# A change to a kernel

A Trainium2 kernel in raw Bass. Each change is traced through the code before it is run; then its result is given, and at the end why.

## The inputs

From the reference program:

~~~python
kernel_name = 'mk_seq_postln_d1_jaxref_r8_12b81b'
~~~

The reference program's inputs, by name, type and shape:

~~~text
L0_attn_x: float32 [16, 512, 128]
L0_attn_W1_q: float32 [64, 256]
L0_attn_W2_q: float32 [64, 256]
L0_attn_W1_k: float32 [64, 128]
L0_attn_W2_k: float32 [64, 128]
L0_attn_Wv: float32 [128, 128]
L0_attn_bv: float32 [128]
L0_attn_Wo: float32 [128, 128]
L0_attn_bo: float32 [128]
L0_ffn_Wg_s: float32 [256, 128]
L0_ffn_Wu_s: float32 [256, 128]
L0_ffn_Wd_s: float32 [128, 256]
L0_ffn_Wg: float32 [8, 256, 128]
L0_ffn_Wu: float32 [8, 256, 128]
L0_ffn_Wd: float32 [8, 128, 256]
L0_ffn_Wr: float32 [8, 128]
L0_ffn_rb: float32 [8]
~~~

## The kernel

This version passes the check below. Parts that the changes do not touch are left out, as marked.

~~~python
import concourse.bass as bass
from concourse import mybir
from contextlib import ExitStack
FP32 = mybir.dt.float32
FP16 = mybir.dt.float16
I32 = mybir.dt.int32
ALU = mybir.AluOpType
ACT = mybir.ActivationFunctionType
AX = mybir.AxisListType
P = 128
T = 512
NT = T // P
H = 16
DH = P // H
HP = H // 4
# ... lines 16 to 20 left out
NE = 8
# ... lines 22 to 26 left out
UNIT = 2 * P
CHUNK = 1024
NCHUNK = 5
# ... lines 30 to 48 left out
def block_program(nc, x, W1_q, W2_q, W1_k, W2_k, Wv, bv, Wo, bo, Wg_s, Wu_s, Wd_s, Wg, Wu, Wd, Wr, rb, out):
    NB = x.shape[0]
    ctx = ExitStack()
    with ctx:
# ... lines 53 to 85 left out
        qkT = sb1("qkT", [P, 2, HP, 2, T], FP16)
        probs = sb1("probs", [P, 2, NCHUNK, CHUNK])
        oT_raw = sb1("oT_raw", [P, HP, T])
# ... lines 89 to 96 left out
        x1 = sb1("x1", [P, 2, NT, P])
# ... lines 98 to 114 left out
        slot_i = sb1("slot_i", [P, 2, 2, NT], I32)
# ... lines 116 to 119 left out
        x1_dram = nc.dram_tensor("x1_scratch", (NB, T, P), FP32).ap()
# ... lines 121 to 123 left out
        S = [pb(f"S{i}", [P, CHUNK]) for i in range(2)]
        O = [pb(f"O{i}", [P, T]) for i in range(2)]
        W0 = pb("W0", [P, T])
        W1 = pb("W1", [P, T])
        W = [W0, W1]
# ... lines 129 to 133 left out
        feat_done = sem("feat_done"); featT_full = sem("featT_full"); featT_read = sem("featT_read")
        s_full = sem("s_full"); s_exp = sem("s_exp"); masked = sem("masked"); pv_done = sem("pv_done")
        o_read = sem("o_read")
# ... lines 137 to 140 left out
        x1_done = sem("x1_done"); x1_out = [sem("x1_out0"), sem("x1_out1")]
        dve_step = sem("dve_step"); pool_step = sem("pool_step")
        xres_done = sem("xres_done"); parted = sem("parted"); pad_done = sem("pad_done"); split_done = sem("split_done")
# ... lines 144 to 146 left out
        rows_ready = sem("rows_ready"); rows_out = [sem("rows_out0"), sem("rows_out1")]; mate_done = sem("mate_done"); bv_spread = sem("bv_spread")
        loads = [
            (w_nat[0:64, 0, :], W1_q[:, 0:P]), (w_nat[64:128, 0, :], W1_k),
            (w_nat[0:64, 1, :], W2_q[:, 0:P]), (w_nat[64:128, 1, :], W2_k),
            (w_nat[:, 2, :], Wv), (w_nat[0:64, 3, :], W1_q[:, P:2 * P]), (w_nat[64:128, 3, :], W2_q[:, P:2 * P]),
            (w_nat[:, 4, :], Wo),
            (bv_col[:, :], bv.rearrange("(p o) -> p o", o=1)),
# ... lines 154 to 163 stand in the diff
            body(NB - 1, 1, False, True)
        def routes(b):
            return not (isinstance(b, int) and b < 2)
        def products(dst, many, one):
            d = dst[:, :, :].rearrange("p (s h) l -> p s h l", s=2)
            q_many, k_many = (p12[:, many, s].rearrange("p t h c -> p (t h) c") for s in range(2))
# ... lines 170 to 175 left out
        block = block_scope.enter_context(nc.Block())
        @block.sync
        def _(sp):
            for dst, src in loads:
                sp.dma_start(dst, src).then_inc(wts_in, 16)
            for par in range(2):
# ... lines 182 to 204 stand in the diff
        def _(pool):
            steps = [0]
            def then_wait(ins):
                steps[0] += 1
                ins.then_inc(pool_step, 1)
                pool.wait_ge(pool_step, steps[0])
# ... lines 211 to 213 left out
            for m in (ident, ident16):
                pool.affine_select(out=m[:, :], in_=m[:, :], compare_op=ALU.not_equal, fill=1.0, base=0,
# ... lines 216 to 224 left out
            pool.iota(iota_i[:, :, :], pattern=[[0, NT], [1, NE]], base=-100, channel_multiplier=0)\
                .then_inc(consts, 1)
            pool.iota(place_i[:, :, :], pattern=[[NTOK, 2], [P, NT]], base=0, channel_multiplier=1).then_inc(consts, 1)
            pool.memset(ones16[:, :], 1.0).then_inc(consts, 1)
            pool.wait_ge(consts, 10)
            pool.affine_select(out=tri[:, :], in_=ones16[:, :], compare_op=ALU.is_gt, fill=0.0, base=0,
                               pattern=[[1, P]], channel_multiplier=-1).then_inc(consts, 1)
            for e in range(NE):
                pool.memset(next_slot[:, e:e + 1], float(e * CAP)).then_inc(consts, 1)
            pool.memset(pad_rows[:, :, 0:P + 1], 0.0).then_inc(pad_done, 1)
            pool.memset(pad_rows[:, :, P + 1:P + 2].bitcast(I32), 2 * NTOK).then_inc(pad_done, 1)
            pool.wait_ge(pad_done, 2)
# ... lines 237 to 246 stand in the diff
                            out_offset=bass.IndirectOffsetOnAxis(ap=slot_i[:, par, k, t:t + 1], axis=0),
                            bounds_check=TAIL - 1, oob_is_err=False).then_inc(rows_out[par], 16)
            def line_products(c):
                pool.wait_ge(proj_read, NT * (c + 1))
                pool.wait_ge(prodB_read, c)
                for dst, many, one in products(prodB, 0, 1):
                    pool.tensor_tensor(dst, many, one, ALU.mult).then_inc(prodB_done, 1)
# ... lines 254 to 261 stand in the diff
                        v = probs[:, g % 2, c, col:col + (n - 1) * step + P] if step == P or n == 1 else None
                        if v is None:
                            v = probs[:, g % 2, c, col:col + n * step].rearrange("p (n k) -> p n k", n=n)[:, :, 0:P]
                        else:
                            v = v.rearrange("p (n k) -> p n k", n=n)
                        pool.affine_select(out=v, in_=v, compare_op=ALU.is_ge, fill=0.0, base=0,
# ... lines 268 to 287 stand in the diff
        NPROD = 6
        @block.tensor
        def _(pe):
            pe.wait_ge(consts, CONSTS)
            pe.wait_ge(wts_in, 16 * len(loads))
            for j in range(5):
# ... lines 294 to 296 left out
            def transpose_x(c, par):
                pe.wait_ge(xin_in[par], 16 * (c // 2 + 1) if isinstance(c, int) else 16 * ((c - par) // 2 + 1))
                for t in range(NT):
                    mm = pe.transpose(W0[:, t * P:(t + 1) * P], x_in[:, par, t, :], ident[:, :])
                mm.then_inc(xT_full, 1)
# ... lines 302 to 313 left out
            def transpose_feat(c, g):
                w = W[(g + 1) % 2][:, :].bitcast(FP16).rearrange("p (s n) -> p s n", s=2)
                if g == 0:
                    pe.wait_ge(feat_done, c + 1)
                else:
                    pe.wait_ge(featT_read, HP * c + g - 1)
                for s in range(2):
                    for t in range(NT):
                        first = s * NT * H + t * H + 4 * g
                        mm = pe.transpose(w[:, s, t * P:(t + 1) * P],
                                          feat[:, first:first + 4, :].rearrange("p h f -> p (h f)"), ident16[:, :])
                mm.then_inc(featT_full, 1)
            MATES = len(BANK_MATE)
            mates = [0]
            def scores(b, par, g, chunks):
                if chunks[0] == 0:
                    mates[0] = 0
                for c in chunks:
                    n = NCHUNK * HP * b + NCHUNK * g + c
                    if not (isinstance(n, int) and n < 2):
                        pe.wait_ge(s_exp, n - 1)
                    if c == 0:
                        pe.wait_ge(featT_read, HP * b + g + 1)
                    for (j, kb), (cc, col) in PIECES.items():
                        if cc == c:
                            q = qkT[32 * j:32 * j + 32, par, g, 0, kb * P:T]
                            k = qkT[32 * j:32 * j + 32, par, g, 1, kb * P:(kb + 1) * P]
                            if (j, kb) in BANK_MATE:
                                mates[0] += 1
                                pe.wait_ge(mate_done, MATES * (HP * b + g) + mates[0])
                            mm = pe.matmul(S[(g + c) % 2][:, col:col + T - kb * P], k, q, start=True, stop=True)
# ... lines 345 to 362 stand in the diff
                        pe.wait_ge(rank_read, c)
                    pe.wait_ge(o_read, HP * (c + 1))
                    if after:
                        pe.wait_ge(proj_read, NT * (c + 3))
                    else:
                        pe.wait_ge(y_read, c)
                elif t > 1:
                    pe.wait_ge(outT_read, NT * c + t - 1)
                for g in range(HP):
                    mm = pe.transpose(W[(t + 1) % 2][:, g * P:(g + 1) * P], oT_raw[:, g, t * P:(t + 1) * P], ident[:, :])
                mm.then_inc(outT_full, 1)
            def transpose_o(c):
                pe.wait_ge(outT_read, NT * (c + 1))
                for t in range(NT):
                    mm = pe.transpose(W0[:, t * P:(t + 1) * P], o_tok[:, t, :], ident[:, :])
                mm.then_inc(oT_full, 1)
            def project_out(c):
                pe.wait_ge(oT_read, c + 1)
                for t in range(NT):
                    mm = pe.matmul(W0[:, t * P:(t + 1) * P], oT[:, t * P:(t + 1) * P], w_oT[:, :], start=True, stop=True)
                mm.then_inc(y_full, 1)
# ... lines 384 to 392 left out
            for g in range(HP):
                transpose_feat(0, g)
            def transpose_x1(c, par):
                pe.wait_ge(split_done, c + 1)
                pe.wait_ge(rank_read, c + 1)
                if not (isinstance(c, int) and c == NB - 1):
# ... lines 399 to 401 left out
                for s in range(2):
                    for t in range(NT):
                        mm = pe.transpose(w[:, s, t * P:(t + 1) * P], halves[:, t, s * P:(s + 1) * P], ident16[:, :])
                mm.then_inc(x1T_full, 1)
            def router(c, par):
                pe.wait_ge(x1T_read, c + 1)
                for t in range(NT):
                    for n, (a, w) in enumerate(((0, 0), (0, 1), (1, 0))):
                        mm = pe.matmul(W1[:, t * NE:(t + 1) * NE], x1T[:, par, a, t * P:(t + 1) * P], wr_T[:, w, :],
                                       start=(n == 0), stop=(n == 2))
                mm.then_inc(logit_full, 1)
            def ranks(c):
                pe.wait_ge(picks_done, c + 1)
                pe.matmul(W1[:, 0:NT * NE], tri[:, :], picks[:, :, :].rearrange("p t e -> p (t e)"), start=True,
                          stop=False, skip_group_check=True)
                for t in range(NT):
                    n = NT - t
                    src = spread(picks[:, t:t + 1, :], 1, n)
                    mm = pe.matmul(W1[:, (t + 1) * NE:(NT + 1) * NE].rearrange("p (n e) -> p n e", n=n), ones16[:, :],
# ... lines 421 to 461 stand in the diff
                    if not first:
# ... lines 463 to 476 stand in the diff
            project_out(NB - 1)
            for c in (NB - 2, NB - 1):
                transpose_x1(c, c % 2)
                router(c, c % 2)
                ranks(c)
        @block.scalar
        def _(act):
            def copy_projection(c, par, t):
                act.wait_ge(proj_full, NT * c + t + 1)
                if t == 0:
                    act.wait_ge(prodB_done, NPROD * c)
                    act.wait_ge(prodB_read, c)
                    if not (isinstance(c, int) and c < 2):
                        act.wait_ge(pv_done, HP * (c - 1))
# ... lines 491 to 494 left out
            def exps(b, g, chunks):
                for c in chunks:
                    n = HP * b + g
                    act.wait_ge(s_full, NCHUNK * n + c + 1)
                    if c == 0 and not (isinstance(n, int) and n < 2):
                        act.wait_ge(pv_done, n - 1)
                    act.activation(probs[:, g % 2, c, :], S[(g + c) % 2][:, :], ACT.Exp,
                                   scale=-SCALE / SPLIT_UP ** 2).then_inc(s_exp, 1)
            def copy_out(b, g):
                act.wait_ge(pv_done, HP * b + g + 1)
                if g == 0:
                    act.wait_ge(outT_full, NT * b)
                act.copy(oT_raw[:, g, :], O[g % 2][:, :]).then_inc(o_read, 1)
# ... lines 508 to 517 left out
            def load_x(c, par):
                act.wait_ge(xres_done, c - 1) if not (isinstance(c, int) and c < 2) else None
                act.dma_start(x_in[:, par], x[bass.ds(c, 1)].rearrange("a (t p) d -> p (a t) d", p=P))\
                    .then_inc(xin_in[par], 16)
            load_x(0, 0)
            load_x(1, 1)
            for t in range(NT):
                copy_projection(0, 0, t)
            def body(b, par, first, last):
                if not first and not last:
                    load_x(b + 1, 1 - par)
# ... lines 529 to 559 stand in the diff
            copy_oT(NB - 1)
            for c in (NB - 2, NB - 1):
                copy_x1T(c, c % 2)
                tanh_logits(c)
        @block.vector
        def _(dve):
            base, count = [0], [0]
            def chain(ins):
                ins.then_inc(dve_step, 1)
                count[0] += 1
                dve.wait_ge(dve_step, base[0] + count[0])
# ... lines 571 to 604 left out
            def lines_a(c):
                dve.wait_ge(proj_read, NT * (c + 1))
                for dst, many, one in products(prodA, 1, 0):
                    ins = dve.tensor_tensor(dst, many, one, ALU.mult)
                chain(ins)
                dve.wait_ge(prodB_done, NPROD * (c + 1))
                chain(dve.tensor_tensor(prodA[:, :, :], prodA[:, :, :], prodB[:, :, :], ALU.subtract))
                ins = dve.tensor_tensor(prodB[:, :, :], prodA[:, :, :], prodA[:, :, :], ALU.mult)
                chain(ins)
                chain(dve.tensor_reduce(nrm[:, :], prodB[:, :, :], AX.X, ALU.add))
# ... lines 615 to 626 left out
            def lines_c(c):
# ... lines 628 to 630 left out
                dve.wait_ge(featT_full, HP * c)
# ... lines 632 to 639 left out
            def copy_feat(c, par, g):
                dve.wait_ge(featT_full, HP * c + g + 1)
                dve.tensor_copy(qkT[:, par, g, :, :].rearrange("p s n -> p (s n)"),
                                W[(g + 1) % 2][:, :].bitcast(FP16)).then_inc(featT_read, 1)
# ... lines 644 to 650 left out
            def residual(c, par):
# ... lines 652 to 659 left out
                dve.sem_inc(parted, 1)
# ... lines 661 to 664 left out
            def norm_out(c, par):
                dve.wait_ge(rstd_done, c + 1)
                dve.wait_ge(x1_out[par], 16 * ((c - par) // 2) + 16)
                for t in range(NT):
                    ins = dve.tensor_scalar(x1[:, par, t, :], ysum[:, t, :], meanvar[:, t, 0:1], rstd[:, t:t + 1],
                                            ALU.subtract, ALU.mult)
                ins.then_inc(x1_done, 1)
            def split(c, par):
                dve.wait_ge(x1_done, c + 1)
                dve.wait_ge(rows_out[par], 2 * NT * 16 * ((c - par) // 2) + 16)
                h = xrow[:, par, :, 0, 0:P].bitcast(FP16)
                chain(dve.tensor_scalar(h[:, :, 0:P], x1[:, par, :, :], UP, None, ALU.mult))
# ... lines 677 to 687 stand in the diff
                for k, src in enumerate((prob, rest)):
                    if k:
                        chain(dve.scalar_tensor_tensor(out=rest, in0=one[:, 0], scalar=-4.0, in1=prob, op0=ALU.mult,
                                                       op1=ALU.add))
                    chain(dve.tensor_reduce(rmax[:, k, :], src, AX.X, ALU.max))
                    chain(dve.tensor_tensor(eq, src, per_expert(rmax[:, k, :]), ALU.is_equal))
                    chain(dve.tensor_tensor(cand, eq, iota_e[:, :, :], ALU.mult))
                    chain(dve.tensor_reduce(rmin[:, :], cand, AX.X, ALU.min))
                    chain(dve.tensor_tensor(one[:, k], cand, per_expert(rmin[:, :]), ALU.is_equal))
                dve.tensor_tensor(picks[:, :, :], one[:, 0], one[:, 1], ALU.add).then_inc(picks_done, 1)
                tail = xrow[:, par].rearrange("p t k w -> p k t w")
                dve.tensor_scalar(tail[:, :, :, P], rmax[:, :, :], 1.0 / (UP * H_UP), None, ALU.mult)
                chain(dve.tensor_copy(tail[:, :, :, P + 1].bitcast(I32), place_i[:, :, :]))
                dve.tensor_scalar(place_i[:, :, :], place_i[:, :, :], T, None, ALU.add)
            def per_expert(v):
                return spread(v.rearrange("p (t o) -> p t o", o=1), 2, NE)
            def slots(c, par):
                dve.wait_ge(rank_full, c + 1)
                slot = rt["slot"][:, :, :]
                chain(dve.tensor_tensor(slot, W1[:, 0:NT * NE].rearrange("p (t e) -> p t e", t=NT),
                                        spread(next_slot[:, :].rearrange("p (o e) -> p o e", o=1), 1, NT), ALU.add))
                dve.tensor_tensor(next_slot[:, :], next_slot[:, :], W1[:, NT * NE:(NT + 1) * NE], ALU.add)\
                    .then_inc(rank_read, 1)
                for k in range(2):
                    ins = dve.tensor_tensor(oneslot[:, k], one[:, k], slot, ALU.mult)
                chain(ins)
                chain(dve.tensor_reduce(slot_f[:, :, :], oneslot[:, :, :, :], AX.X, ALU.add))
                dve.tensor_copy(slot_i[:, par], slot_f[:, :, :]).then_inc(rows_ready, 1)
            def add_bias(c, par):
                dve.wait_ge(xT_full, c + 1)
                dve.tensor_tensor(xres[:, par, :, :], x_in[:, par, :, :],
                                  spread(bo_bc[:, :].rearrange("p (o n) -> p o n", o=1), 1, NT), ALU.add)\
                    .then_inc(xres_done, 1)
            copy_xT(0)
            lines_a(0)
            lines_b(0)
            lines_c(0)
            for g in range(HP):
                copy_feat(0, 0, g)
            add_bias(0, 0)
            def body(b, par, first, last):
# ... lines 729 to 779 stand in the diff
        NSH = NTOK // UNIT
        NRT = 2 * NTOK // UNIT + NE
        NRING = 4
        phase2 = ctx.enter_context(ExitStack())
        def sb2(name, shape, dt=FP32):
            return phase2.enter_context(nc.sbuf_tensor(name, shape, dt))
# ... lines 786 to 836 left out
        def over_units(eng, body):
# ... lines 838 to 840 left out
            with eng.Fori(1, NSH // R) as i:
# ... lines 842 to 845 left out
            with eng.Fori(1, NRT // R) as i:
# ... lines 847 to 851 left out
        def _(sp):
            for e in range(NX):
                for k in range(3):
                    sp.dma_start(w_raw[:, e, 2 * k:2 * k + 2, :], w_src[e][k]).then_inc(w2_in[e], 16)
            def body(u, n, r, i, shared):
                if shared:
                    if not isinstance(i, int):
                        sp.wait_ge(acc_done, n - NRING + 1)
                    half = r % 2
                    b = (n - half) // 2
                    sp.dma_start(xT_sh[:, r], x1T_dram[bass.ds(b, 1), :, :, half * UNIT:(half + 1) * UNIT]
                                 .rearrange("a p s n -> p (a s) n")).then_inc(sh_in[r], 16)
                    sp.dma_start(x1_in[:, r], x1_dram[bass.ds(b, 1), half * UNIT:(half + 1) * UNIT, :]
                                 .rearrange("o (a p) d -> p (o a) d", p=P)).then_inc(sh_in[r], 16)
                    return
                if isinstance(u, int) and u == NSH:
                    sp.wait_ge(slot_end_done, 1)
                    for e in range(NE):
                        at = sp.value_load(slot_end[0:1, e:e + 1], min_val=e * CAP, max_val=e * CAP + NTOK)
                        sp.dma_start(rows_dram[bass.ds(at, UNIT)].rearrange("(a p) w -> p a w", p=P), pad_rows[:, :, :])\
                            .then_inc(pads_out, 16)
                    sp.wait_ge(pads_out, 16 * NE)
                    sp.wait_ge(table_done, 1)
                if not isinstance(i, int):
                    sp.wait_ge(z_out[r], 2 * 16 * i)
                at = sp.value_load(unit_row[0:1, bass.ds(n, 1)], min_val=0, max_val=TAIL)
                sp.dma_start(rows[:, r], rows_dram[bass.ds(at, UNIT)].rearrange("(a p) w -> p a w", p=P))\
                    .then_inc(rt_in[r], 16)
            over_units(sp, body)
            for r in range(NRING):
                sp.wait_ge(z_out[r], 2 * 16 * (NRT // NRING))
            def load_z(b, par):
                for k in range(2):
                    sp.dma_start(z[:, par, k], z_dram[bass.ds(b * T + k * NTOK, T)].rearrange("(t p) d -> p t d", p=P))\
# ... lines 886 to 888 left out
            def finish(b, par, more):
                sp.wait_ge(res_done, b + 1)
                sp.dma_start(out[bass.ds(b, 1)].rearrange("a (t p) d -> p (a t) d", p=P), res[:, par])\
                    .then_inc(res_out[par], 16)
                if more:
                    sp.wait_ge(zsum_done, b + 1)
                    load_z(b + 2, par)
            with sp.Fori(0, NB // 2 - 1) as i:
# ... lines 897 to 900 left out
            for par in range(2):
                sp.wait_ge(res_out[par], 16 * NB // 2)
        @block2.gpsimd
        def _(pool):
            pool.iota(unit_i[:, :], pattern=[[1, NRT]], base=0, channel_multiplier=0).then_inc(consts2, 1)
            def body(u, n, r, i, shared):
                if shared:
                    return
                pool.wait_ge(y_ready, n + 1)
                pool.sem_inc(parted, 1)
                for a in range(2):
                    pool.indirect_dma_start(
                        out=z_dram, in_=y[:, r, a, :], in_offset=None,
                        out_offset=bass.IndirectOffsetOnAxis(ap=rows[:, r, a, P + 1:P + 2].bitcast(I32), axis=0),
                        bounds_check=2 * NTOK - 1, oob_is_err=False).then_inc(z_out[r], 16)
            for u in range(NRING):
                body(NSH + u, u, u, 0, False)
            with pool.Fori(1, NRT // NRING) as i:
                for r in range(NRING):
                    body(NSH + NRING * i + r, NRING * i + r, r, i, False)
            def finish(b, par, i):
                pool.wait_ge(z_in[par], 32 * (i + 1))
                if not isinstance(i, int):
# ... lines 924 to 929 left out
            with pool.Fori(1, NB // 2) as i:
# ... lines 931 to 933 left out
        def _(pe):
            for e in range(NX):
                pe.wait_ge(w2_in[e], 48)
                for h, (a, n) in enumerate(((0, 4), (4, 2))):
                    if e:
                        pe.wait_ge(w2T_lo, 2 * e + h - 1)
                    for k in range(n):
                        mm = pe.transpose(W[h][:, k * P:(k + 1) * P], w_raw[:, e, a + k, :], ident[:, :])
                    mm.then_inc(w2T_full, 1)
            pe.wait_ge(w2T_lo, 2 * NX)
            def gate_up(u, r, xT, e):
                if not (isinstance(u, int) and u < 2):
                    pe.wait_ge(hid_done, u - 1)
                for k in range(4):
                    for n, (a, w) in enumerate(((0, 0), (1, 0), (0, 1))):
                        mm = pe.matmul(S[r % 2][:, k * UNIT:(k + 1) * UNIT], weights(e, w, k), xT[:, a, :],
                                       start=(n == 0), stop=(n == 2))
                mm.then_inc(gu_full, 1)
            def weights(e, w, k):
                if isinstance(e, int):
                    return w_T[:, e, w, k, :]
                return w_T[:, bass.ds(e, 1), w, k, :].rearrange("p o n -> p (o n)")
            def down(u, r, e, shared):
                pe.wait_ge(lo_done, u + 1)
                if isinstance(u, int) and u < NSH + 2:
# ... lines 959 to 965 left out
                for a in range(2):
                    n = 0
                    for k in range(2):
                        for h, w in ((0, 0), (0, 1), (1, 0)):
                            mm = pe.matmul(O[par][:, a * P:(a + 1) * P],
# ... lines 971 to 973 left out
                mm.then_inc(down_full, 1)
            def transposes(n, r, i):
                pe.wait_ge(rt_in[r], 16 * (i + 1))
                if not (isinstance(n, int) and n < 2):
                    pe.wait_ge(xT2_read, n - 1)
                w = W[r % 2][:, 0:UNIT].bitcast(FP16).rearrange("p (s m) -> p s m", s=2)
                for s in range(2):
                    for a in range(2):
                        src = rows[:, r, a, s * P // 2:(s + 1) * P // 2].bitcast(FP16)
                        mm = pe.transpose(w[:, s, a * P:(a + 1) * P], src, ident16[:, :])
                mm.then_inc(xT2_full, 1)
            def body(u, n, r, i, shared):
                first = isinstance(n, int) and n == 0
                if shared:
                    pe.wait_ge(sh_in[r], 32 * (i + 1))
                    gate_up(u, r, xT_sh[:, r], 0)
                    if not first:
                        down(u - 1, r - 1, 0, True)
                    return
                if first:
                    pe.wait_ge(table_done, 1)
                    transposes(0, 0, 0)
                    down(u - 1, r - 1, 0, True)
                expert = pe.value_load(unit_expert[0:1, bass.ds(n, 1)], min_val=1, max_val=NE)
                pe.wait_ge(xT2_read, n + 1)
                gate_up(u, r, xT_rt[:, r % 2], expert)
                if not first:
                    before = pe.value_load(unit_expert[0:1, bass.ds(n - 1, 1)], min_val=1, max_val=NE)
                    down(u - 1, r - 1, before, False)
                if not (isinstance(n, int) and n == NRT - 1):
                    nxt = (r + 1) % NRING
                    transposes(n + 1, nxt, i if nxt else i + 1)
# ... lines 1006 to 1008 left out
            with pe.Fori(1, NSH // R) as i:
# ... lines 1010 to 1013 left out
            with pe.Fori(1, NRT // R - 1) as i:
# ... lines 1015 to 1019 left out
            last = pe.value_load(unit_expert[0:1, NRT - 1:NRT], min_val=1, max_val=NE)
            down(NSH + NRT - 1, R - 1, last, False)
        @block2.scalar
        def _(act):
# ... lines 1024 to 1035 left out
            def body(u, n, r, i, shared):
                act.wait_ge(gu_full, u + 1)
                if not (isinstance(u, int) and u < 2):
                    act.wait_ge(hid_done, u - 1)
                act.activation(th[:, r % 2, :], S[r % 2][:, 0:2 * UNIT], ACT.Tanh, scale=0.5 / UP ** 2)\
                    .then_inc(gate_tanh, 1)
                if not shared and not (isinstance(n, int) and n == 0):
                    send(n - 1, (r - 1) % NRING, i if r else i - 1)
                act.wait_ge(hid_done, u + 1)
                if not (isinstance(u, int) and u < 2):
                    act.wait_ge(down_full, u - 1)
                act.copy(hid16[:, r % 2, 0, :], hid[:, r % 2, :]).then_inc(hi_done, 1)
            over_units(act, body)
            send(NRT - 1, NRING - 1, NRT // NRING - 1)
            def finish(b, par, i):
                act.wait_ge(shift_done, b + 1)
                if not isinstance(i, int):
# ... lines 1053 to 1059 left out
            with act.Fori(1, NB // 2) as i:
# ... lines 1061 to 1063 left out
        def _(dve):
            count = [0]
            base = [0]
            def chain(ins):
                ins.then_inc(step2, 1)
                count[0] += 1
                dve.wait_ge(step2, base[0] + count[0])
# ... lines 1071 to 1101 left out
            def copy_xT(n, r):
                dve.wait_ge(xT2_full, n + 1)
                if not (isinstance(n, int) and n < 2):
# ... lines 1105 to 1107 left out
            def add_shared(n, r):
                dve.wait_ge(down_full, n + 1)
                dst = acc[:, bass.ds(2 * n, 2), :] if not isinstance(n, int) else acc[:, 2 * n:2 * n + 2, :]
# ... lines 1111 to 1113 left out
            def body(u, n, r, i, shared):
                par = r % 2
                first = isinstance(n, int) and n == 0
                dve.wait_ge(gate_tanh, u + 1)
                if not (isinstance(u, int) and u < 2):
# ... lines 1119 to 1125 left out
                if shared and not first:
                    add_shared(n - 1, r - 1 if r else NRING - 1)
                if not shared:
                    if first:
                        add_shared(NSH - 1, NRING - 1)
                    if not (isinstance(n, int) and n == NRT - 1):
# ... lines 1132 to 1139 left out
            with dve.Fori(1, NSH // R) as i:
# ... lines 1141 to 1145 left out
            with dve.Fori(1, NRT // R - 1) as i:
# ... lines 1147 to 1152 left out
            def finish(b, par, i):
                base[0], count[0] = at + PER2 * b, 0
                dve.wait_ge(zsum_done, b + 1)
                if not isinstance(i, int):
                    dve.wait_ge(res_done, b - 1)
                src = acc[:, NT * b:NT * (b + 1), :] if isinstance(b, int) else acc[:, bass.ds(NT * b, NT), :]
# ... lines 1159 to 1163 left out
                dve.sem_inc(parted, 1)
# ... lines 1165 to 1175 left out
            with dve.Fori(1, NB // 2) as i:
# ... lines 1177 to 1195 left out
~~~

## The check

Each version is built for the chip and then run in the instruction-level simulator with its race detector on. The run must end, and the outputs must be finite and agree with the reference within bounds. A version can fail by a data race, a semaphore race, a deadlock, NaN or inf, wrong values, a read of memory that it has not written, or a refusal by the build. The simulator fills memory that was never written with NaN and refuses most reads of bytes that still belong to an earlier tile. The race detector takes semaphore waits and drains, with what follows from them, as order. Queue order serves between TensorE's matmuls and transposes, except in the row-tile case below; on another engine it does not order a compute instruction's write after an earlier compute instruction's read, whatever the distance. It also counts as data races, when nothing orders them, two engines on one PSUM bank and 32-partition quadrant, reads included; two matmuls from different row tiles of one tiling mode into one bank and quadrant; and two Pool instructions in which different Q7 cores both read or both write the same 16 partitions, the cores being counted from each operand's start partition. A wait on an engine's compute instruction covers its earlier compute instructions. Most reads of SBUF or PSUM bytes last written under another tensor's name are refused, padding included.

## Change 1, to the kernel above

~~~diff
--- before.py
+++ after.py
@@ -154,10 +154,12 @@
             (bo_bc[:, :], bo.partition_broadcast(P)), (wr_raw[:, :], Wr), (rb_bc[:, :], rb.partition_broadcast(P)),
         ]
         CONSTS = 11 + NE
+        PEEL = 4
         def over_batches(eng, body):
             body(0, 0, True, False)
-            body(1, 1, False, False)
-            with eng.Fori(1, NB // 2 - 1) as i:
+            for b in range(1, PEEL):
+                body(b, b % 2, False, False)
+            with eng.Fori(PEEL // 2, NB // 2 - 1) as i:
                 body(2 * i, 0, False, False)
                 body(2 * i + 1, 1, False, False)
             body(NB - 2, 0, False, False)
@@ -182,23 +184,23 @@
                 sp.sem_inc(x1_out[par], 16)
                 sp.sem_inc(x1T_out[par], 16)
             def body(b, par, first, last):
-                if not first:
-                    sp.wait_ge(x1_done, b)
-                    sp.dma_start(x1_dram[bass.ds(b - 1, 1)].rearrange("a (t p) d -> p (a t) d", p=P), x1[:, 1 - par])\
-                        .then_inc(x1_out[1 - par], 16)
                 if routes(b):
+                    store_x1(b - 2, par)
                     store_x1T(b - 2, par)
+            def store_x1(c, par):
+                sp.wait_ge(x1_done, c + 1)
+                sp.dma_start(x1_dram[bass.ds(c, 1)].rearrange("a (t p) d -> p (a t) d", p=P), x1[:, par])\
+                    .then_inc(x1_out[par], 16)
             def store_x1T(c, par):
                 sp.wait_ge(x1T_read, c + 1)
                 sp.dma_start(x1T_dram[bass.ds(c, 1)].rearrange("a p s n -> p (a s) n"), x1T[:, par])\
                     .then_inc(x1T_out[par], 16)
             over_batches(sp, body)
-            store_x1T(NB - 2, 0)
-            store_x1T(NB - 1, 1)
+            for c in (NB - 2, NB - 1):
+                store_x1(c, c % 2)
+                store_x1T(c, c % 2)
             for par in range(2):
                 sp.wait_ge(x1T_out[par], 16 * NB // 2 + 16)
-            sp.wait_ge(x1_done, NB)
-            sp.dma_start(x1_dram[NB - 1].rearrange("(t p) d -> p t d", p=P), x1[:, 1]).then_inc(x1_out[1], 16)
             for par in range(2):
                 sp.wait_ge(x1_out[par], 16 * NB // 2 + 16)
         @block.gpsimd
@@ -237,10 +239,11 @@
             for par in range(2):
                 pool.dma_start(rows_dram[TAIL + par * P:TAIL + (par + 1) * P], pad_rows[:, par, :])\
                     .then_inc(rows_out[par], 16)
-            def dispatch(c, par):
-                pool.wait_ge(rows_ready, c + 1)
-                pool.sem_inc(parted, 1)
-                for t in range(NT):
+            def dispatch(c, par, tiles):
+                if tiles[0] == 0:
+                    pool.wait_ge(rows_ready, c + 1)
+                    pool.sem_inc(parted, 1)
+                for t in tiles:
                     for k in range(2):
                         pool.indirect_dma_start(
                             out=rows_dram, in_=xrow[:, par, t, k, :], in_offset=None,
@@ -254,8 +257,8 @@
             def inv_std(c):
                 pool.wait_ge(var_done, c + 1)
                 pool.tensor_tensor(rstd[:, :], vareps[:, :], minus_half[:, :], ALU.pow).then_inc(rstd_done, 1)
-            def mask(b, g):
-                for c in range(NCHUNK):
+            def mask(b, g, chunks=range(NCHUNK)):
+                for c in chunks:
                     pool.wait_ge(s_exp, NCHUNK * HP * b + NCHUNK * g + c + 1)
                     pool.sem_inc(parted, 1)
                     for col, n, step in SQUARES[c]:
@@ -268,20 +271,31 @@
                                            pattern=[[0, n], [1, P]], channel_multiplier=-1).then_inc(masked, 1)
             line_products(0)
             def body(b, par, first, last):
+                sends = not (isinstance(b, int) and b < 3)
                 mask(b, 0)
-                mask(b, 1)
+                if sends:
+                    dispatch(b - 3, 1 - par, (0,))
+                mask(b, 1, (0, 1))
                 if not last:
                     line_products(b + 1)
-                mask(b, 2)
+                mask(b, 1, (2, 3, 4))
+                if sends:
+                    dispatch(b - 3, 1 - par, (1,))
+                mask(b, 2, (0, 1))
+                if sends:
+                    dispatch(b - 3, 1 - par, (2,))
+                mask(b, 2, (2, 3, 4))
+                mask(b, 3, (0, 1))
+                if sends:
+                    dispatch(b - 3, 1 - par, (3,))
+                mask(b, 3, (2, 3, 4))
                 if not first:
                     inv_std(b - 1)
-                mask(b, 3)
-                if routes(b):
-                    dispatch(b - 2, par)
             over_batches(pool, body)
+            dispatch(NB - 3, 1, range(NT))
             inv_std(NB - 1)
-            dispatch(NB - 2, 0)
-            dispatch(NB - 1, 1)
+            dispatch(NB - 2, 0, range(NT))
+            dispatch(NB - 1, 1, range(NT))
             for par in range(2):
                 pool.wait_ge(rows_out[par], 2 * NT * 16 * NB // 2 + 16)
         NMASK = sum(len(v) for v in SQUARES.values())
@@ -345,18 +359,20 @@
                             if (j, kb) in BANK_MATE.values():
                                 mm.then_inc(mate_done, 1)
                     mm.then_inc(s_full, 1)
-            def weigh(b, par, g):
-                pe.wait_ge(masked, NMASK * (HP * b + g + 1))
+            def weigh(b, par, g, blocks):
                 n = HP * b + g
-                if not (isinstance(n, int) and n < 2):
-                    pe.wait_ge(o_read, n - 1)
-                for kb in range(NT):
+                if blocks[0] == 0:
+                    pe.wait_ge(masked, NMASK * (n + 1))
+                    if not (isinstance(n, int) and n < 2):
+                        pe.wait_ge(o_read, n - 1)
+                for kb in blocks:
                     for j in range(4):
                         c, col = PIECES[(j, kb)]
                         mm = pe.matmul(O[g % 2][32 * j:32 * j + 32, kb * P:T], v_aug[:, par, kb, 4 * g + j, :],
                                        probs[:, g % 2, c, col:col + T - kb * P], start=(kb == 0), stop=(kb == NT - 1),
                                        skip_group_check=True)
-                mm.then_inc(pv_done, 1)
+                if blocks[-1] == NT - 1:
+                    mm.then_inc(pv_done, 1)
             def transpose_out(c, t, after):
                 if t == 0:
                     if isinstance(c, int) and c == NB - 1:
@@ -421,41 +437,62 @@
                                    src, start=False, stop=(t == NT - 1), skip_group_check=True)
                 mm.then_inc(rank_full, 1)
             def body(b, par, first, last):
-                scores(b, par, 0, (0, 1))
+                def logits(g, c):
+                    scores(b, par, g, (c,))
+                logits(0, 0)
                 if not first:
-                    weigh(b - 1, 1 - par, 3)
-                pe.wait_ge(featT_read, HP * (b + 1))
+                    weigh(b - 1, 1 - par, 3, (0,))
+                logits(0, 1)
+                if not first:
+                    weigh(b - 1, 1 - par, 3, (1, 2, 3))
+                if not last:
+                    pe.wait_ge(featT_read, HP * (b + 1))
+                    transpose_x(b + 1, 1 - par)
+                logits(0, 2)
                 if routes(b):
                     pe.wait_ge(rank_read, b - 1)
                 if not last:
-                    transpose_x(b + 1, 1 - par)
-                scores(b, par, 0, (2, 3, 4))
-                if not last:
                     project(b + 1, 0)
+                logits(0, 3)
+                if not last:
                     project(b + 1, 1)
-                scores(b, par, 1, (0, 1))
-                weigh(b, par, 0)
-                scores(b, par, 1, (2, 3, 4))
+                logits(0, 4)
                 if not last:
                     project(b + 1, 2)
+                logits(1, 0)
+                weigh(b, par, 0, (0,))
+                logits(1, 1)
+                weigh(b, par, 0, (1, 2, 3))
+                if not last:
                     project(b + 1, 3)
+                logits(1, 2)
                 if not first:
-                    for t in range(NT):
-                        transpose_out(b - 1, t, not last)
-                scores(b, par, 2, (0, 1))
-                weigh(b, par, 1)
-                scores(b, par, 2, (2, 3, 4))
+                    transpose_out(b - 1, 0, not last)
+                    transpose_out(b - 1, 1, not last)
+                logits(1, 3)
+                if not first:
+                    transpose_out(b - 1, 2, not last)
+                    transpose_out(b - 1, 3, not last)
+                logits(1, 4)
                 if routes(b):
                     transpose_x1(b - 2, par)
+                logits(2, 0)
+                weigh(b, par, 1, (0,))
+                logits(2, 1)
+                weigh(b, par, 1, (1, 2, 3))
+                logits(2, 2)
                 if not first:
                     transpose_o(b - 1)
-                scores(b, par, 3, (0, 1))
-                weigh(b, par, 2)
+                logits(2, 3)
                 if routes(b):
                     router(b - 2, par)
                 if not first:
                     project_out(b - 1)
-                scores(b, par, 3, (2, 3, 4))
+                logits(2, 4)
+                logits(3, 0)
+                weigh(b, par, 2, (0,))
+                logits(3, 1)
+                weigh(b, par, 2, (1, 2, 3))
                 if routes(b):
                     pe.wait_ge(logit_read, b - 1)
                 if not last:
@@ -463,14 +500,18 @@
                         pe.wait_ge(y_read, b)
                     else:
                         pe.wait_ge(proj_read, 2 * NT)
-                    for g in range(HP):
+                for g in range(3):
+                    if not last:
                         transpose_feat(b + 1, g)
+                    logits(3, 2 + g)
+                if not last:
+                    transpose_feat(b + 1, 3)
                 if routes(b):
                     if not last:
                         pe.wait_ge(featT_read, HP * (b + 1) + 3)
                     ranks(b - 2)
             over_batches(pe, body)
-            weigh(NB - 1, 1, 3)
+            weigh(NB - 1, 1, 3, (0, 1, 2, 3))
             for t in range(NT):
                 transpose_out(NB - 1, t, False)
             transpose_o(NB - 1)
@@ -529,31 +570,33 @@
                 exps(b, 0, (0, 1, 2))
                 if not first:
                     copy_out(b - 1, 3)
-                exps(b, 0, (3, 4))
+                exps(b, 0, (3,))
                 if not last:
                     copy_projection(b + 1, 1 - par, 0)
+                exps(b, 0, (4,))
+                if not last:
                     copy_projection(b + 1, 1 - par, 1)
-                exps(b, 1, (0, 1, 2))
-                if first:
-                    copy_out(b, 0)
-                exps(b, 1, (3, 4))
+                exps(b, 1, (0,))
                 if not last:
                     copy_projection(b + 1, 1 - par, 2)
+                exps(b, 1, (1,))
+                if not last:
                     copy_projection(b + 1, 1 - par, 3)
-                exps(b, 2, (0,))
-                if not first:
-                    copy_out(b, 0)
-                exps(b, 2, (1, 2))
-                copy_out(b, 1)
-                exps(b, 2, (3, 4))
+                exps(b, 1, (2, 3))
+                copy_out(b, 0)
+                exps(b, 1, (4,))
                 if routes(b):
                     copy_x1T(b - 2, par)
+                exps(b, 2, (0, 1, 2))
+                copy_out(b, 1)
                 if not first:
                     copy_oT(b - 1)
-                exps(b, 3, (0, 1, 2))
-                copy_out(b, 2)
+                exps(b, 2, (3, 4))
+                exps(b, 3, (0, 1))
                 if routes(b):
                     tanh_logits(b - 2)
+                exps(b, 3, (2,))
+                copy_out(b, 2)
                 exps(b, 3, (3, 4))
             over_batches(act, body)
             copy_out(NB - 1, 3)
@@ -677,11 +720,12 @@
                 chain(dve.scalar_tensor_tensor(out=h[:, :, P:2 * P], in0=x1[:, par, :, :], scalar=UP,
                                                in1=h[:, :, 0:P], op0=ALU.mult, op1=ALU.subtract))
                 dve.tensor_copy(xrow[:, par, :, 1, 0:P], xrow[:, par, :, 0, 0:P]).then_inc(split_done, 1)
-            def choose(c, par):
+            def read_logits(c):
                 dve.wait_ge(logit_full, c + 1)
                 dve.scalar_tensor_tensor(out=rt["logit"][:, :, :], in0=W1[:, 0:NT * NE].rearrange("p (t e) -> p t e", t=NT),
                                          scalar=1.0 / UP ** 2, in1=rb4[:, :, :], op0=ALU.mult, op1=ALU.add)\
                     .then_inc(logit_read, 1)
+            def choose(c, par):
                 dve.wait_ge(tanh_done, c + 1)
                 prob, eq, cand, rest = (rt[n][:, :, :] for n in ("prob", "eq", "cand", "rest"))
                 chain(dve.tensor_scalar(prob, prob, 0.5, 0.5, ALU.mult, ALU.add))
@@ -729,51 +773,62 @@
                 count[0] = 0
                 if not last:
                     copy_xT(b + 1)
+                if routes(b):
+                    norm_out(b - 2, par)
+                    split(b - 2, par)
+                if not last:
+                    lines_a(b + 1)
                 if not first:
                     for t in range(NT):
                         normalise(b - 1, t)
                 if not last:
-                    lines_a(b + 1)
                     lines_b(b + 1)
                     lines_c(b + 1)
                 if routes(b):
-                    choose(b - 2, par)
+                    read_logits(b - 2)
                 if not first:
                     residual(b - 1, 1 - par)
                 if not last:
-                    for g in range(HP):
-                        copy_feat(b + 1, 1 - par, g)
+                    copy_feat(b + 1, 1 - par, 0)
+                    copy_feat(b + 1, 1 - par, 1)
+                if routes(b):
+                    choose(b - 2, par)
+                if not last:
+                    copy_feat(b + 1, 1 - par, 2)
+                    copy_feat(b + 1, 1 - par, 3)
+                    add_bias(b + 1, 1 - par)
                 if routes(b):
                     slots(b - 2, par)
-                if not first:
-                    norm_out(b - 1, 1 - par)
-                    split(b - 1, 1 - par)
-                if not last:
-                    add_bias(b + 1, 1 - par)
                 base[0] = base[0] + count[0]
             per = 4 + (4 + 12 + 2) + 2 + 2 + 13 + 3
             base[0] = count[0]
             body(0, 0, True, False)
-            body(1, 1, False, False)
+            for b in range(1, PEEL):
+                body(b, b % 2, False, False)
             start = base[0]
-            with dve.Fori(1, NB // 2 - 1) as i:
-                base[0] = start + (i - 1) * (2 * per)
+            with dve.Fori(PEEL // 2, NB // 2 - 1) as i:
+                base[0] = start + (i - PEEL // 2) * (2 * per)
                 body(2 * i, 0, False, False)
                 assert count[0] == per, count[0]
                 body(2 * i + 1, 1, False, False)
                 assert count[0] == per
-            base[0] = start + (NB // 2 - 2) * 2 * per
+            base[0] = start + (NB // 2 - 1 - PEEL // 2) * 2 * per
             body(NB - 2, 0, False, False)
             body(NB - 1, 1, False, True)
             count[0] = 0
             for t in range(NT):
                 normalise(NB - 1, t)
+            norm_out(NB - 2, 0)
+            split(NB - 2, 0)
             residual(NB - 1, 1)
+            read_logits(NB - 2)
+            choose(NB - 2, 0)
             norm_out(NB - 1, 1)
             split(NB - 1, 1)
-            for c in (NB - 2, NB - 1):
-                choose(c, c % 2)
-                slots(c, c % 2)
+            slots(NB - 2, 0)
+            read_logits(NB - 1)
+            choose(NB - 1, 1)
+            slots(NB - 1, 1)
         block_scope.close()
         phase1.close()
         NX = NE + 1
~~~

### Trace

1. Hunks, in order.
 - `over_batches`: peels b=0..3, and the loop then starts at i=2.
 - SP: `store_x1(b-2)` replaces the store of b-1 (x1, `x1_done`, `x1_out`), and the tail is rebuilt.
 - Pool: `dispatch` takes tiles and moves from body c+2 to body c+3 (xrow, slot_i, `rows_out`). `mask` takes chunks. `inv_std` moves after mask 3.
 - PE: `weigh` takes blocks. Scores go chunk by chunk, with the W0/W1 work placed between them. The `featT_read` wait goes under `not last`.
 - ACT: projection copies, `copy_out`, `copy_x1T` and `copy_oT` move between exps.
 - DVE: `choose` is split, `norm_out`/`split` run one body later, `lines_a` precedes `normalise`, `choose` sits between feature copies, and the bases and epilogue change.

2. Peel and bases. Is a threshold off? Body 1 has no routing; bodies 2 and 3 do. `start` is taken after body 3, and the loop gives `start + (i - 2) * 2 * per`, which is start at i=2. The loop runs NB/2-3 trips, and the closing base is `start + (NB//2 - 1 - 2) * 2 * per`. Choose has 1+5+6+1=13 chains, slots 3 and split 2. `read_logits` adds none. The formula still holds by its printed terms (sum 42), and the assertion guards it. Symbolic b is at least 4, so `sends` and `routes` are right.

3. x1 and SP. `norm_out(c)` runs in DVE body c+2 and waits for `x1_out[par]` at 16*(c//2)+16. c=0 needs 16, from the initial `sem_inc`; c=2 needs 32, from `store_x1(0)` in SP body 2. In SP body b, `store_x1(b-2)` waits `x1_done` b-1, set early in DVE body b. One store per parity is in flight, so no foreign increment can fill a wait. The final total of 16*NB/2+16 holds.

4. ysum, meanvar, rstd and vareps now live across a body boundary. Can `residual(b-1)` overwrite them early? `norm_out(b-2)` stands before it in body b, and the chains of `split` give the DVE wait between read and write. Pool writes rstd for b-1 after `var_done` b, which follows the read by `norm_out(b-2)`. Vareps is rewritten by `residual(b-1)` after DVE waited `rstd_done` b-1 inside `norm_out(b-2)`. In the epilogue `norm_out(NB-2)` also precedes `residual(NB-1)`. Whether hidden scratch aliases these tensors is in left-out lines.

5. xrow and slot_i. `dispatch(c)` is now in Pool body c+3. The next writer is `split(c+2)` in DVE body c+4, which waits `rows_out[par]` at 128*((c+2-par)//2)+16. For c=0 that is 144 = 16+8*16, all of dispatch 0. `slots(c+2)` and the tail writes of choose come later still. Tiles 1 to 3 have no wait of their own, but Pool has already passed `rows_ready`. For split(NB-1), the Pool tail issues `dispatch(NB-3, 1, range(NT))` first, needing only slots(NB-3) from DVE body NB-1. No cycle.

6. `add_bias(b+1, 1-par)` writes xres[1-par], read by `residual(b-1)`. At b=1 neither split nor choose lies between them. Is the write ordered? `copy_feat(2, 0, 0)` waits `featT_full` 9. The PE transpose behind it follows the PE wait on `y_read` 1, which residual(0) signals. Residual also has two chains by `per`. Its exact increment lines are left out, but this path puts a wait there.

7. W0 and W1 on PE. `transpose_x` now precedes the `rank_read` wait. It writes W0 only, while ranks live in W1; `project` comes after the wait. In the last body `pe.wait_ge(featT_read, HP * (b + 1))` is gone. `transpose_out(NB-2, 1)` writes W0, last read by `copy_feat(NB-1, ., 3)`. What orders it?

8. `rank_read` must start one ahead: body 2 waits for 1 before `ranks(0)`, in the old code too, and the starting increment is left out. So `rank_read >= b-1` at b=NB-1 means slots(NB-4) is done, in DVE body NB-2. There `copy_feat(b+1, 1 - par, 3)` stands before `slots(b-2)`, so the wait covers it. Closed by that DVE order. W1 was cleared by the wait of `ranks` on `featT_read` HP*(b+1)+3, and by the same rank wait.

9. Split `weigh`. The first part starts the group in O[g%2] with `start=(kb == 0)`. One score chunk follows, writing only S. The Trainium skill's PSUM page confines a clearing of written-bits to the bank and quadrants written, so O keeps its partial sum. The waits on masks and `o_read` stand before block 0, and `pv_done` comes only with block 3. Mates reset at chunk 0 of each head group, so their count persists over the single-chunk calls.

10. Cycle search, middle body.
 - weigh(b,0) needs exp(0,4). ACT first does projection copy 0, which PE issued after logits(0,2).
 - project 3 needs earlier copies, after exps(0,4) at most; those scores are issued.
 - DVE `lines_a(b+1)` waits for Pool products, which need mask(1,0..1), rows_ready b-2 and projection copy 3. ACT gives that copy after exps(1,1).
 - PE `transpose_out(b-1,2)` waits for normalise 0, behind those lines. ACT `copy_out(b,0)` waits for the output transposes; nothing in that path needs exps(1,4).
 - `transpose_x1(b-2)` needs `split_done`, from early in DVE body b, which rests on dispatch(b-4) in Pool body b-1.

11. Later in the body.
 - `copy_x1T` sits after exps(1,4) and its transpose after logits(1,4).
 - `copy_oT` follows `copy_out(b,1)`. PE has by then issued weigh 1 after logits(2,1) and `transpose_o` after logits(2,2).
 - `choose` waits for tanh, which ACT issues after exps(3,1). PE has logits(3,1) before the feature transposes.
 - Feature transpose 3 needs copies 0 and 1 only, both ahead of choose. `ranks` needs copy 2 and picks, both before `slots`.
 - Pool's late `inv_std(b-1)` needs residual(b-1), which needs no later Pool instruction. Closed.

12. probs and O reuse. exps(b,2,0) waits `pv_done` HP*b+1, weigh(b,0) complete after logits(1,1). weigh(b,2) waits `o_read` HP*b+1, `copy_out(b,0)`, now before exps(1,4). `copy_out(b,0)` overwrites oT_raw after `outT_full` 4b, all four transposes of b-1.

13. Epilogue. DVE: normalise, norm_out/split NB-2, residual, read and choose NB-2, norm_out/split NB-1, slots NB-2. PE `ranks(NB-2)` needs only picks; `transpose_x1(NB-1)` needs `split_done` NB and slots(NB-2), both reached. Pool's `inv_std(NB-1)` comes after dispatch(NB-3) and before dispatch(NB-2), so norm_out(NB-1) is fed. `one` and `picks` are not rewritten until slots(NB-2) is done. place_i advances in batch order.

14. Weighing: no fault found. The riskiest new access is `transpose_out(NB-2, 1)` into W0 without the feature wait, closed by the `rank_read` wait and `copy_feat` before `slots`. Next is xrow under the later dispatch, closed by the `rows_out` wait in `split`. Left-out lines (scratch aliasing, residual) keep some doubt. The forecast is a pass.

Verdict before the run: it passes the check (chance of passing: 83 in 100).

### Result

The version passed the check.

## Why change 1 passed

A near version read memory that it had not written, or went out of bounds:

~~~text
RuntimeError: Attempt to read data for sbuf tensor slot_i (id: 64) accessed memory that's uninitialized
~~~

From that version to this one:

~~~diff
--- before.py
+++ after.py
@@ -155,8 +155,10 @@
         ]
         CONSTS = 11 + NE
+        PEEL = 4
         def over_batches(eng, body):
             body(0, 0, True, False)
-            body(1, 1, False, False)
-            with eng.Fori(1, NB // 2 - 1) as i:
+            for b in range(1, PEEL):
+                body(b, b % 2, False, False)
+            with eng.Fori(PEEL // 2, NB // 2 - 1) as i:
                 body(2 * i, 0, False, False)
                 body(2 * i + 1, 1, False, False)
@@ -802,13 +804,14 @@
             base[0] = count[0]
             body(0, 0, True, False)
-            body(1, 1, False, False)
+            for b in range(1, PEEL):
+                body(b, b % 2, False, False)
             start = base[0]
-            with dve.Fori(1, NB // 2 - 1) as i:
-                base[0] = start + (i - 1) * (2 * per)
+            with dve.Fori(PEEL // 2, NB // 2 - 1) as i:
+                base[0] = start + (i - PEEL // 2) * (2 * per)
                 body(2 * i, 0, False, False)
                 assert count[0] == per, count[0]
                 body(2 * i + 1, 1, False, False)
                 assert count[0] == per
-            base[0] = start + (NB // 2 - 2) * 2 * per
+            base[0] = start + (NB // 2 - 1 - PEEL // 2) * 2 * per
             body(NB - 2, 0, False, False)
             body(NB - 1, 1, False, True)
~~~

The fragile place is the guard in the Pool body: `sends = not (isinstance(b, int) and b < 3)`. It can turn a send off only while `b` is a Python integer. `dispatch` now runs three bodies late, so bodies 0, 1 and 2 must all be unrolled. `for b in range(1, PEEL):` with `PEEL = 4` does that, and the loop starts at `PEEL // 2`, where `b` is 4. The first send is then `dispatch(0, 0, (0,))` in body 3, behind `pool.wait_ge(rows_ready, c + 1)` with value 1, which `slots(0, 0)` meets after writing `slot_i[:, 0]`.

The near version peels only bodies 0 and 1 and enters the loop at `i` = 1. Body 2 then has a loop value for `b`, `sends` is true, and the call is `dispatch(-1, 1, (0,))`. Its wait is for `rows_ready` 0, which always holds, and its offsets come from `slot_i[:, 1, k, 0:1]`, first written by `slots(1, 1)` in DVE body 3. The message names `slot_i` as uninitialized. The rule comes from the code's guard together with the check's refusal of unwritten reads. Before the change two peeled bodies were enough, since `routes` tests `b < 2` and the lag was two. The DVE bases moved with the peel, so `base[0]` is still `start` on the first trip.

The trace in hindsight. The forecast was right. Step 2 decided it: it has the loop start at i=2, takes symbolic `b` as at least 4, and finds `sends` right. It does not spell out what a shorter peel would do, and step 14 ranks the W0 write as riskiest instead. Recounted: `per` is 4+18+2+2+13+3 = 42, the loop makes NB/2-3 trips, and `rows_out` for c=2 is 128+16 = 144. Steps 4 and 6 lean on left-out lines (scratch aliasing, the body of `residual`), and step 8 infers an unseen starting increment of `rank_read`. The pass settles these doubts for the simulator's check; no chip run is shown.

To carry over. When a change makes a stage lag one more iteration behind a loop whose skip guard works only on Python integers, check that the peeled iterations cover the new lag, and evaluate the guard and the stage's index on the first symbolic trip.
